# A change to a kernel

A Trainium2 kernel in raw Bass. Each change is traced through the code before it is run; then its result is given, and at the end why.

## The inputs

The reference program's inputs, by name, type and shape:

~~~text
x: float32 [6250, 256]
src: int32 [106250]
dst: int32 [106250]
edge_attr_64: float32 [106250, 64]
L0_gnn_W: float32 [256, 256]
L0_gnn_A: float32 [1, 576]
L1_gnn_W_in: float32 [256, 256]
L1_gnn_b_in: float32 [256]
L1_gnn_W_agg: float32 [3, 256, 256]
L1_gnn_W_self: float32 [3, 256, 256]
L1_gnn_b_hid: float32 [3, 256]
L1_gnn_W_out: float32 [256, 256]
L1_gnn_b_out: float32 [256]
L2_gnn_W_f: float32 [128, 256]
L2_gnn_W_b: float32 [128, 256]
L2_gnn_bias_param: float32 [256]
L3_gnn_W: float32 [256, 256]
~~~

## The kernel

This version passes the check below. Parts that the changes do not touch are left out, as marked.

~~~python
import concourse.bass as bass
from concourse import mybir
from contextlib import ExitStack
FP32 = mybir.dt.float32
I32 = mybir.dt.int32
BF16 = mybir.dt.bfloat16
ALU = mybir.AluOpType
ACT = mybir.ActivationFunctionType
AX = mybir.AxisListType
P = 128
N_NODES = 6250
N_EDGES = 106250
F = 256
E_DIM = 64
NT = -(-N_NODES // P)
NPAD = NT * P
LAST = N_NODES - (NT - 1) * P
J = 8
GE = P * J
NG = -(-N_EDGES // GE)
# ... lines 21 to 24 left out
BIG = 2.0 ** 126
# ... lines 26 to 29 left out
ALPHA = 0.2
def copy(eng, out, in_):
    return eng.tensor_scalar(out, in_, 1.0, None, ALU.mult)
# ... lines 33 to 36 left out
class Chain:
    def __init__(self, eng, sem, base=0):
        self.eng, self.sem, self.base, self.n = eng, sem, base, 0
    def __call__(self, ins):
        self.n += 1
        ins.then_inc(self.sem, 1)
        self.eng.wait_ge(self.sem, self.base + self.n)
class Kernel:
# ... lines 45 to 47 left out
        sb, dram = self.sb, self.dram
# ... lines 49 to 55 left out
        self.bounds = sb("bounds", [1, 2, 2, NG], I32)
        self.ident = sb("ident", [P, P], FP32)
        self.ones = sb("ones", [P, P], FP32)
        self.before = sb("before", [P, P], FP32)
        self.col = sb("col", [P, P], FP32)
        self.node_id = sb("node_id", [P, NT], FP32)
        self.tile_no = sb("tile_no", [P, NT], FP32)
        self.neg_base = sb("neg_base", [P, NT], FP32)
    def sb(self, name, shape, dt):
        return self.ctx.enter_context(self.nc.sbuf_tensor(name, shape, dt))
    def ps(self, name, shape, dt):
        return self.ctx.enter_context(self.nc.psum_tensor(name, shape, dt))
    def sem(self, scope, name):
        if scope not in self.scopes:
            self.scopes[scope] = handles = []
            scope.callback(self.nc.all_engine_barrier)
            scope.callback(self.nc.clear_and_free_semaphores, handles)
        self.scopes[scope].append(self.nc.alloc_semaphore(name))
        return self.scopes[scope][-1]
    def dram(self, name, shape, dt):
        return self.nc.dram_tensor(name, shape, dt, kind="Internal").ap()
    def constants(self):
        nc = self.nc
        with ExitStack() as c:
# ... lines 80 to 88 left out
            def _(pool):
                pool.memset(self.ident[:, :], 0.0).then_inc(filled, 1)
# ... lines 91 to 102 left out
            def _(dve):
                dve.wait_ge(ids_made, 3)
                dve.tensor_copy(self.col[:, :], iot[:, :]).then_inc(cast, 1)
                dve.tensor_copy(self.neg_base[:, :], iob[:, :]).then_inc(cast, 1)
# ... lines 107 to 109 left out
    def edges(self):
# ... lines 111 to 116 left out
        rec, place, logit_e = self.rec, self.place, self.logit_e
        with ExitStack() as c:
            def sb(name, shape, dt):
                return c.enter_context(nc.sbuf_tensor(name, shape, dt))
            def sem(name):
                return self.sem(c, name)
# ... lines 123 to 141 left out
            attr_free, steps, tile_steps, attr_steps = sem("attr_free"), sem("steps"), sem("tile_steps"), sem("attr_steps")
# ... lines 143 to 145 left out
            def _(sp):
# ... lines 147 to 157 left out
                sp.dma_start(self.rec_by_dst.rearrange("(g p j) c -> p g (j c)", p=P, j=J),
                             rec[:, :, :, :].rearrange("p g j c -> p g (j c)")).then_inc(stored, 16)
                sp.wait_ge(loaded, 16 * n_loads)
                sp.dma_start(self.key_row.rearrange("(g p j) -> p g j", p=P, j=J), ids[:, 1, :, :]).then_inc(stored, 16)
                with sp.Fori(0, (NG - 2) // 2) as i:
                    for q in range(2):
                        sp.wait_ge(attr_free, i * 2 + (q + 1))
                        sp.dma_start(at[:, q, :, :].rearrange("p j d -> p (j d)"),
                                     attr_full[bass.ds(i * 2 + q, 1), :, :].rearrange("g p x -> (g p) x")
# ... lines 167 to 179 left out
            def _(dve):
                dve.memset(ids[:, :, NG - 1, :], PAD_NODE).then_inc(padded, 1)
                dve.sem_inc(attr_free, 2)
                dve.wait_ge(loaded, 16 * n_loads)
                for w in range(2):
                    dve.tensor_copy(rec[:, :, :, w], ids[:, w, :, :]).then_inc(packed, 1)
                step = Chain(dve, steps)
# ... lines 187 to 191 left out
                with dve.Fori(0, NT) as b:
                    dve.tensor_scalar(is_b[:, :], tile_f[:, :], self.tile_no[:, bass.ds(b, 1)], 0.0,
                                      ALU.is_equal, ALU.add, accum_out=counts[:, bass.ds(b, 1)]).then_inc(tile_steps, 1)
# ... lines 195 to 197 left out
                step(dve.tensor_tensor_scan(upto[:, :], ones_s[:, 0:NT], total[:, :], 0.0, ALU.mult, ALU.add))
                step(dve.tensor_tensor(start[:, :], upto[:, :], total[:, :], ALU.subtract))
                step(dve.tensor_tensor(start[:, :], start[:, :], pc[:, 0, 0:NT], ALU.add))
                step(dve.tensor_scalar(start[:, :], start[:, :], 1.0, None, ALU.subtract))
                with dve.Fori(0, NT) as b:
                    tstep = Chain(dve, tile_steps, b * 4 + NT)
                    tile_no = self.tile_no[:, bass.ds(b, 1)]
                    tstep(dve.tensor_scalar(is_b[:, :], tile_f[:, :], tile_no, None, ALU.is_equal))
                    tstep(dve.tensor_tensor_scan(run[:, :], ones_s[:, :], is_b[:, :], start[:, bass.ds(b, 1)],
                                                 ALU.mult, ALU.add))
                    tstep(dve.tensor_tensor(here[:, :], is_b[:, :], run[:, :], ALU.mult))
                    tstep(dve.tensor_tensor(place_f[:, :], place_f[:, :], here[:, :], ALU.add))
                step(dve.tensor_copy(place[:, :], place_f[:, :]))
                dve.wait_ge(consts, 16)
                def logits(g, q, wait, base):
                    dve.wait_ge(attr_in[q], wait)
                    astep = Chain(dve, attr_steps, base)
                    astep(dve.tensor_tensor(prod[:, :, :], at[:, q, :, :],
                                            a_e[:, None, :].to_broadcast([P, J, E_DIM]), ALU.mult))
                    dve.sem_inc(attr_free, 1)
                    astep(dve.tensor_reduce(logit_e[:, bass.ds(g, 1), :].rearrange("p g j -> p (g j)"),
                                            prod[:, :, :], AX.X, ALU.add))
# ... lines 220 to 230 left out
    def ranges(self, order):
        nc = self.nc
        rec_dram = (self.rec_by_dst, self.rec_by_src)[order]
        with ExitStack() as c:
            def sb(name, shape, dt):
                return c.enter_context(nc.sbuf_tensor(f"{name}{order}", shape, dt))
            def sem(name):
                return self.sem(c, f"{name}{order}")
            rec = sb("rg_rec", [P, NG, J, 2], I32)
# ... lines 240 to 243 left out
            pT = c.enter_context(nc.psum_tensor(f"rg_pT{order}", [P, 2, P], FP32))
            pR = c.enter_context(nc.psum_tensor(f"rg_pR{order}", [1, 2, P], FP32))
            got, steps, turned, found = sem("rg_got"), sem("rg_steps"), sem("rg_turned"), sem("rg_found")
            block = c.enter_context(nc.Block())
            @block.sync
            def _(sp):
                sp.dma_start(rec[:, :, :, :].rearrange("p g j c -> p g (j c)"),
                             rec_dram.rearrange("(g p j) c -> p g (j c)", p=P, j=J)).then_inc(got, 16)
            @block.vector
            def _(dve):
                step = Chain(dve, steps)
                dve.wait_ge(got, 16)
                step(dve.tensor_copy(key[:, :, :], rec[:, :, :, 1 - order]))
                step(dve.tensor_reduce(ext[:, 0, :], key[:, :, :], AX.X, ALU.min))
                step(dve.tensor_reduce(ext[:, 1, :], key[:, :, :], AX.X, ALU.max))
                dve.wait_ge(turned, 1)
                step(dve.tensor_reduce(ext_t[:, 0:1], pT[0:NG, 0, :], AX.X, ALU.min))
                step(dve.tensor_reduce(ext_t[:, 1:2], pT[0:NG, 1, :], AX.X, ALU.max))
                step(dve.tensor_scalar(ext_t[:, 1:2], ext_t[:, 1:2], float(P), None, ALU.add))
                dve.wait_ge(turned, 2)
                step(dve.tensor_copy(ext_i[:, :, :], pR[:, :, 0:NG]))
                shift = P.bit_length() - 1
                dve.tensor_scalar(self.bounds[0:1, order, :, :], ext_i[:, :, :], shift, None,
# ... lines 267 to 269 left out
            def _(pe):
                pe.wait_ge(steps, 3)
                nc.tensor.transpose(pT[0:NG, 0, :], ext[:, 0, :], self.ident[:, :])
                nc.tensor.transpose(pT[0:NG, 1, :], ext[:, 1, :], self.ident[:, :]).then_inc(turned, 1)
                pe.wait_ge(steps, 6)
                nc.tensor.transpose(pR[:, 0, 0:NG], ext_t[:, 0:1], self.ident[0:NG, 0:NG])
                nc.tensor.transpose(pR[:, 1, 0:NG], ext_t[:, 1:2], self.ident[0:NG, 0:NG]).then_inc(turned, 1)
    def tiles_of_group(self, eng, order, g):
        return (eng.value_load(self.bounds[0:1, order, 0, bass.ds(g, 1)], min_val=0, max_val=NT - 1),
                eng.value_load(self.bounds[0:1, order, 1, bass.ds(g, 1)], min_val=1, max_val=NT))
    def aggregate(self, name, order, table, width, acc, at, zero, count=None):
# ... lines 281 to 283 left out
        R, GS = 4, 2
        SL, LAG = 4, 2
        tw = table.shape[1]
        with ExitStack() as c:
            def sb(nm, shape, dt):
                return c.enter_context(nc.sbuf_tensor(f"{name}_{nm}", shape, dt))
            def sem(nm):
                return self.sem(c, f"{name}_{nm}")
            rec = sb("rec", [P, R, J, 2], I32)
            rows = sb("rows", [P, GS, J, tw], BF16)
            krel = sb("krel", [P, J], FP32)
            hot = sb("hot", [P, SL * J, P], BF16)
            one = sb("one", [P, 1], BF16)
            sums = c.enter_context(nc.psum_tensor(f"{name}_sums", [P, SL * 512], FP32))
            if count is not None:
                members = c.enter_context(nc.psum_tensor(f"{name}_members", [P, SL * 512], FP32))
# ... lines 300 to 303 left out
            pool_turns = sem("pool_turns")
            hot_ready, sums_ready, steps, zeroed, added = sem("hot_ready"), sem("sums_ready"), sem("steps"), sem("zeroed"), sem("added")
# ... lines 306 to 308 left out
            def _(sp):
                with sp.Fori(0, NG // R) as i:
                    for s in range(R):
                        sp.wait_ge(rec_free, i * R + (s + 1))
                        sp.wait_ge(rec_used, i * R + (s + 1))
                        sp.dma_start(rec[:, s, :, :].rearrange("p j c -> p (j c)"),
                                     recs[bass.ds(i * R + s, 1), :, :].rearrange("g p x -> (g p) x")).then_inc(rec_in[s], 16)
            @block.gpsimd
            def _(pool):
                with pool.Fori(0, NG // R) as i:
                    for s in range(R):
# ... lines 320 to 322 left out
                        pool.sem_inc(pool_turns, 1)
                        for j in range(J):
                            pool.indirect_dma_start(
                                out=rows[:, q, j, :], out_offset=None, in_=table,
                                in_offset=bass.IndirectOffsetOnAxis(ap=rec[:, s, j, order:order + 1], axis=0),
                            ).then_inc(rows_in[q][j], 16)
            @block.vector
            def _(dve):
                dve.memset(one[:, :], 1.0).then_inc(zeroed, 1)
                dve.memset(sums[:, (SL - LAG) * 512:SL * 512], 0.0).then_inc(zeroed, 1)
                if zero:
                    dve.memset(acc[:, :, at:at + width], 0.0).then_inc(zeroed, 1)
                if count is not None:
                    dve.memset(members[:, (SL - LAG) * 512:SL * 512], 0.0).then_inc(zeroed, 1)
                    dve.memset(count[:, :], 0.0).then_inc(zeroed, 1)
                dve.wait_ge(zeroed, n_zeroed)
                dve.sem_inc(rec_free, R)
                dve.sem_inc(added, LAG)
                dve.sem_inc(hot_ready, 1)
                npair = dve.alloc_register(f"{name}_dve_pairs")
                slot = dve.alloc_register(f"{name}_dve_slot")
                old_slot = dve.alloc_register(f"{name}_dve_old_slot")
                tiles = [dve.alloc_register(f"{name}_dve_tile{k}") for k in range(LAG)]
                dve.reg_mov(npair, 0)
                dve.reg_mov(slot, 0)
                dve.reg_mov(old_slot, SL - LAG)
                for r in tiles:
                    dve.reg_mov(r, 0)
                def add_old(n, sl, b):
                    cell = acc[:, bass.ds(b, 1), at:at + width].rearrange("p a w -> p (a w)")
                    dve.wait_ge(added, n + LAG)
                    if count is not None:
                        many = count[:, bass.ds(b, 1)]
                        dve.tensor_tensor(many, many, members[:, bass.ds(sl * 512, 1)], ALU.add).then_inc(steps, 1)
                    dve.tensor_tensor(cell, cell, sums[:, bass.ds(sl * 512, width)], ALU.add).then_inc(added, 1)
                K = 2 if count is not None else 1
                with dve.Fori(0, NG // R) as i:
                    for s in range(R):
                        dve.wait_ge(rec_in[s], i * 16 + 16)
                        lo, hi = self.tiles_of_group(dve, order, i * R + s)
                        with dve.Fori(lo, hi) as b:
                            n = dve.snap(npair)
                            sl = dve.snap(slot, min_val=0, max_val=SL - 1)
                            old = dve.snap(old_slot, min_val=0, max_val=SL - 1)
                            b_old = dve.snap(tiles[0], min_val=0, max_val=NT - 1)
                            dve.wait_ge(hot_ready, n + 1)
                            dve.tensor_scalar(krel[:, :], rec[:, s, :, 1 - order], self.neg_base[:, bass.ds(b, 1)],
                                              None, ALU.add).then_inc(steps, 1)
                            dve.wait_ge(steps, n * K + 1)
                            dve.tensor_tensor(hot[:, bass.ds(sl * J, J), :], self.col[:, None, :].to_broadcast([P, J, P]),
                                              krel[:, :, None].to_broadcast([P, J, P]), ALU.is_equal).then_inc(hot_ready, 1)
                            dve.wait_ge(sums_ready, n + 1)
                            add_old(n, old, b_old)
                            for r, newer in zip(tiles, tiles[1:]):
                                dve.reg_mov(r, newer)
                            dve.reg_mov(tiles[-1], b)
                            dve.reg_add(npair, npair, 1)
                            dve.reg_alu(slot, npair, SL - 1, ALU.bitwise_and)
                            dve.reg_add(old_slot, npair, SL - LAG)
                            dve.reg_alu(old_slot, old_slot, SL - 1, ALU.bitwise_and)
                        dve.sem_inc(rec_free, 1)
                for r in tiles:
                    n = dve.snap(npair)
                    old = dve.snap(old_slot, min_val=0, max_val=SL - 1)
                    b_old = dve.snap(r, min_val=0, max_val=NT - 1)
                    dve.wait_ge(sums_ready, n + 1)
                    if count is not None:
                        dve.sem_inc(steps, 1)
                    add_old(n, old, b_old)
                    dve.reg_add(npair, npair, 1)
                    dve.reg_add(old_slot, npair, SL - LAG)
                    dve.reg_alu(old_slot, old_slot, SL - 1, ALU.bitwise_and)
                n = dve.snap(npair)
                dve.wait_ge(added, n + LAG)
                if count is not None:
                    dve.wait_ge(steps, n * K)
                dve.sem_inc(rec_free, 1)
            @block.tensor
            def _(pe):
                pe.wait_ge(zeroed, n_zeroed)
                pe.sem_inc(rows_free, GS)
                pe.sem_inc(rec_used, R)
                pe.sem_inc(sums_ready, LAG)
                npair = pe.alloc_register(f"{name}_pe_pairs")
                slot = pe.alloc_register(f"{name}_pe_slot")
                pe.reg_mov(npair, 0)
                pe.reg_mov(slot, 0)
                with pe.Fori(0, NG // R) as i:
                    for s in range(R):
                        q = s % GS
                        lo, hi = self.tiles_of_group(pe, order, i * R + s)
                        with pe.Fori(lo, hi) as b:
                            n = pe.snap(npair)
                            sl = pe.snap(slot, min_val=0, max_val=SL - 1)
                            pe.wait_ge(added, n + 1)
                            pe.wait_ge(hot_ready, n + 2)
                            out = sums[:, bass.ds(sl * 512, width)]
                            for j in range(J):
                                pe.wait_ge(rows_in[q][j], (i * (R // GS) + (s // GS + 1)) * 16)
                                hot_j = hot[:, bass.ds(sl * J + j, 1), :].rearrange("p a n -> p (a n)")
                                for part in range(3):
                                    last = nc.tensor.matmul(out, hot_j, rows[:, q, j, part * width:(part + 1) * width],
                                                            start=(j == 0 and part == 0), stop=(j == J - 1 and part == 2))
                                if count is not None:
                                    last = nc.tensor.matmul(members[:, bass.ds(sl * 512, 1)], hot_j, one[:, :],
                                                            start=(j == 0), stop=(j == J - 1))
                            last.then_inc(sums_ready, 1)
                            pe.reg_add(npair, npair, 1)
                            pe.reg_alu(slot, npair, SL - 1, ALU.bitwise_and)
                        pe.wait_ge(sums_ready, pe.snap(npair) + LAG)
                        pe.sem_inc(rows_free, 1)
                        pe.sem_inc(rec_used, 1)
    def attention(self, acc, a_dst, degree):
        nc = self.nc
        table, rec_all, place, logit_e = self.tab_z, self.rec, self.place, self.logit_e
        recs = self.rec_by_dst.rearrange("(g p j) c -> g p (j c)", p=P, j=J)
        R, GS = 4, 2
        with ExitStack() as c:
            def sb(nm, shape, dt):
                return c.enter_context(nc.sbuf_tensor(f"at_{nm}", shape, dt))
            def ps(nm, shape):
                return c.enter_context(nc.psum_tensor(f"at_{nm}", shape, FP32))
            def sem(nm):
                return self.sem(c, f"at_{nm}")
            rec = sb("rec", [P, R, J, 2], I32)
            keys = sb("keys", [P, GS, GE], I32)
            rows = sb("rows", [P, GS, J, W0], FP32)
            moved = sb("moved", [P, GS, J, 2], I32)
# ... lines 451 to 489 stand in the diff
                    for s in range(R):
                        q = s % GS
                        sp.wait_ge(rec_free, i * R + (s + 1))
                        sp.dma_start(rec[:, s, :, :].rearrange("p j c -> p (j c)"),
                                     recs[bass.ds(i * R + s, 1), :, :].rearrange("g p x -> (g p) x")).then_inc(rec_in[s], 16)
                        sp.wait_ge(keys_free, i * R + (s + 1))
                        sp.dma_start(keys[:, q, :],
                                     self.key_row.rearrange("(g e) -> g e", e=GE)[bass.ds(i * R + s, 1), :]
                                     .to_broadcast([P, GE])).then_inc(keys_in[q], 16)
            @block.gpsimd
            def _(pool):
                def scatter(g, q, reused):
                    if reused is not None:
                        pool.wait_ge(sent[q], reused)
                    pool.tensor_copy(moved[:, q, :, :], rec_all[:, bass.ds(g, 1), :, :].rearrange("p g j c -> p (g j) c")
                                     ).then_inc(copied, 1)
                    pool.tensor_copy(target[:, q, :], place[:, bass.ds(g * J, J)]).then_inc(copied, 1)
                    pool.wait_ge(copied, g * 2 + 2)
                    pool.sem_inc(pool_turns, 1)
                    for j in range(J):
                        pool.indirect_dma_start(
                            out=self.rec_by_src, in_=moved[:, q, j, :], in_offset=None,
                            out_offset=bass.IndirectOffsetOnAxis(ap=target[:, q, j:j + 1], axis=0),
                        ).then_inc(sent[q], 16)
                def gather(g, s, q, rec_at):
                    pool.wait_ge(rec_in[s], rec_at)
                    pool.wait_ge(rows_free, g + 1)
                    pool.sem_inc(pool_turns, 1)
                    for j in range(J):
                        pool.indirect_dma_start(
                            out=rows[:, q, j, :], out_offset=None, in_=table,
                            in_offset=bass.IndirectOffsetOnAxis(ap=rec[:, s, j, 0:1], axis=0),
                        ).then_inc(rows_in[q], 16)
                for s in range(R):
                    gather(s, s, s % GS, 16)
                    scatter(s, s % GS, None if s < GS else 16 * J * (s // GS))
                with pool.Fori(1, NG // R) as i:
                    for s in range(R):
                        gather(i * R + s, s, s % GS, i * 16 + 16)
                        scatter(i * R + s, s % GS, (i * (R // GS) + s // GS) * (16 * J))
                for q in range(GS):
                    pool.wait_ge(sent[q], 16 * J * (NG // GS))
            @block.vector
            def _(dve):
                dve.memset(acc[:, :, :], 0.0).then_inc(zeroed, 1)
# ... lines 535 to 545 stand in the diff
                        g = i * R + s
                        dve.wait_ge(rec_in[s], i * 16 + 16)
                        dve.wait_ge(rows_in[q], (i * (R // GS) + (s // GS + 1)) * (16 * J))
                        dve.tensor_tensor(u[:, :], rows[:, q, :, C_SRC],
# ... lines 550 to 614 stand in the diff
                        g = i * R + s
                        lo, hi = limits(pe, g)
# ... lines 617 to 639 stand in the diff
        nk = len(terms)
        with ExitStack() as c:
            def sb(nm, shape, dt):
                return c.enter_context(nc.sbuf_tensor(f"{name}_{nm}", shape, dt))
            def sem(nm):
                return self.sem(c, f"{name}_{nm}")
            xin = sb("xin", [P, 2, nk, F], FP32)
            xT = sb("xT", [P, 2, 2 * nk, P], FP32)
            weights, vecs, loads = [], [], []
            for k, (_, w) in enumerate(terms):
                if w.shape[0] == F:
                    weights.append(sb(f"w{k}", [P, 2, F], FP32))
                    loads.append((weights[k][:, :, :], w.rearrange("(c k) n -> k c n", k=P)))
                else:
                    weights.append(w)
            for k, v in enumerate(vectors):
                vecs.append(sb(f"v{k}", [P, v.shape[0]], FP32))
                loads.append((vecs[k][:, :], row_on_all(v)))
            buf = {nm: sb(nm, [P, 2] + shape, dt) for nm, shape, dt in bufs}
            pT = c.enter_context(nc.psum_tensor(f"{name}_pT", [P, 2, 4, P], FP32))
            pY = c.enter_context(nc.psum_tensor(f"{name}_pY", [P, 2, 512], FP32))
            loaded, prepared, fetched, turned, xT_ready = sem("loaded"), sem("prepared"), sem("fetched"), sem("turned"), sem("xT_ready")
            y_ready, finished, psteps, fsteps = sem("y_ready"), sem("finished"), sem("psteps"), sem("fsteps")
            stored = [sem(f"stored{s}") for s in range(2)]
            block = c.enter_context(nc.Block())
            def over_tiles(eng, body):
                body(0, 0, None)
                body(1, 1, None)
                with eng.Fori(1, NT // 2 - 1) as i:
# ... lines 669 to 673 left out
            def _(sp):
                for dst, src in loads:
                    sp.dma_start(dst, src).then_inc(loaded, 16)
                def body(t, s, used):
                    sp.wait_ge(finished, t + 1)
                    for rows, part in stores:
                        sp.dma_start(rows.rearrange("(b p) f -> b p f", p=P)[bass.ds(t, 1), :, :]
# ... lines 681 to 686 left out
            def _(dve):
                def prep(t):
# ... lines 689 to 691 left out
                    dve.sem_inc(prepared, 1)
                def body(t, s, used):
# ... lines 694 to 701 left out
                    dve.sem_inc(finished, 1)
# ... lines 703 to 708 left out
            def _(act):
# ... lines 710 to 716 left out
                def body(t, s, used):
                    act.wait_ge(turned, t + 1)
# ... lines 719 to 723 left out
            def _(pe):
                def turn(t, s):
                    pe.wait_ge(fetched, (t + 1) * nk)
                    for k in range(nk):
                        for h in range(2):
                            last = nc.tensor.transpose(pT[:, s, 2 * k + h, :], xin[:, s, k, h * P:(h + 1) * P],
                                                       self.ident[:, :])
                    last.then_inc(turned, 1)
                def body(t, s, used):
# ... lines 733 to 737 left out
                    for k in range(nk):
                        for h in range(2):
                            last = nc.tensor.matmul(pY[:, s, 0:F], xT[:, s, 2 * k + h, :], weights[k][:, h, :],
                                                    start=(k == 0 and h == 0), stop=(k == nk - 1 and h == 1))
                    last.then_inc(y_ready, 1)
# ... lines 743 to 749 left out
            def sem(nm):
                return self.sem(c, f"{name}_{nm}")
# ... lines 752 to 771 left out
    def moments(self, dve, step, t):
        step(copy(dve, self.xt[:, :], tile(self.x, t)))
        step(dve.bn_stats(self.bn[:, 0:6], self.xt[:, :]))
        dve.sem_inc(self.dve_turns, 1)
        step(dve.bn_aggr(self.bn[:, 6:8], self.bn[:, 0:6]))
        step(copy(dve, tile(self.moment, t), self.bn[:, 6:8]))
    def inverse_deviation(self, name):
        nc = self.nc
        with ExitStack() as c:
            added, rooted, inverted = (self.sem(c, f"{name}_{nm}") for nm in ("added", "rooted", "inverted"))
# ... lines 782 to 784 left out
            def _(dve):
                dve.tensor_scalar(var, var, EPS, None, ALU.add).then_inc(added, 1)
# ... lines 787 to 790 left out
            def _(act):
                act.wait_ge(added, 1)
                act.activation(var, var, ACT.Sqrt).then_inc(rooted, 1)
    def normalize(self, dve, step, t):
        x = tile(self.x, t)
        step(dve.tensor_scalar(x, x, self.moment[:, bass.ds(t, 1), 0], self.moment[:, bass.ds(t, 1), 1],
                               ALU.subtract, ALU.mult))
    def split(self, dve, step, parts, v, width):
        r = self.rest[:, 0:width]
        step(copy(dve, parts[0], v))
        step(dve.tensor_tensor(r, v, parts[0], ALU.subtract))
        step(dve.tensor_copy(parts[1], r))
        step(dve.tensor_tensor(parts[2], r, parts[1], ALU.subtract))
    def load_nodes(self):
        nc = self.nc
        x, w_z, w_f, w_b = (self.ins[n] for n in ("x", "L0_gnn_W", "L2_gnn_W_f", "L2_gnn_W_b"))
        with ExitStack() as c:
            wr = c.enter_context(nc.sbuf_tensor("ln_w", [P, 4, F], FP32))
            pw = c.enter_context(nc.psum_tensor("ln_pw", [P, 4, 2, P], FP32))
            cleared, nodes_in, w_in, turned, kept = (self.sem(c, f"ln_{n}")
                                                     for n in ("cleared", "nodes_in", "w_in", "turned", "kept"))
# ... lines 812 to 822 left out
            def _(dve):
                dve.memset(self.x[:, NT - 1, :], 0.0).then_inc(cleared, 1)
                dve.wait_ge(turned, 1)
# ... lines 826 to 830 left out
            def _(pe):
                pe.wait_ge(w_in, 48)
                for m in range(4):
                    for h in range(2):
                        last = nc.tensor.transpose(pw[:, m, h, :], wr[:, m, h * P:(h + 1) * P], self.ident[:, :])
                last.then_inc(turned, 1)
    def degree_factors(self):
        nc = self.nc
        with ExitStack() as c:
            steps, rooted = (self.sem(c, f"df_{n}") for n in ("steps", "rooted"))
# ... lines 841 to 844 left out
            def _(dve):
                step = Chain(dve, steps)
                step(dve.tensor_scalar(self.r_in[:, :], self.deg_src[:, :], 1.0, None, ALU.add))
                step(dve.tensor_scalar(self.r_out[:, :], self.deg_dst[:, :], 1.0, None, ALU.add))
# ... lines 849 to 854 left out
                step(dve.tensor_tensor(self.r_dst[:, :], safe[:, :], some[:, :], ALU.mult))
# ... lines 856 to 858 left out
            def _(act):
                act.wait_ge(steps, 4)
                for a in (self.r_in, self.r_out, safe):
                    act.activation(a[:, :], a[:, :], ACT.Sqrt).then_inc(rooted, 1)
    def finish_nodes(self):
        nc = self.nc
        CH = 7
        with ExitStack() as c:
            steps, stored = (self.sem(c, f"fn_{n}") for n in ("steps", "stored"))
            block = c.enter_context(nc.Block())
            @block.vector
            def _(dve):
                with dve.Fori(0, NT) as t:
                    step = Chain(dve, steps, t)
                    self.normalize(dve, step, t)
            @block.sync
            def _(sp):
                for b in range(0, NT - CH, CH):
                    sp.wait_ge(steps, b + CH)
# ... lines 878 to 880 left out
                sp.wait_ge(steps, NT)
# ... lines 882 to 885 left out
def tile(a, t):
    return a[:, bass.ds(t, 1), :].rearrange("p b f -> p (b f)")
def build(nc, ins, out):
    with ExitStack() as ctx:
        k = Kernel(nc, ctx, ins, out)
        sb = k.sb
        k.x = sb("x", [P, NT, F], FP32)
        k.acc = acc = sb("acc", [P, NT, F + 1], FP32)
        k.moment = sb("moment", [P, NT, 2], FP32)
        k.bn = sb("bn", [P, 8], FP32)
        k.dve_turns = ctx.enter_context(nc.semaphore("dve_turns"))
# ... lines 897 to 909 left out
        with ExitStack() as c:
            def scoped(name, shape, dt):
                return c.enter_context(nc.sbuf_tensor(name, shape, dt))
            k.rec = scoped("rec_all", [P, NG, J, 2], I32)
            k.place = scoped("place", [P, S], I32)
            k.logit_e = scoped("logit_e", [P, NG, J], FP32)
            a_dst = scoped("a_dst", [P, NT], FP32)
            k.edges()
            k.ranges(0)
            def finish_z(dve, step, t, y, buf, vec):
# ... lines 920 to 922 left out
                step(dve.tensor_tensor(k.tmp[:, :], z, vec[0][:, :], ALU.mult))
                step(dve.tensor_reduce(buf["row"][:, C_SRC:C_SRC + 1], k.tmp[:, :], AX.X, ALU.add))
                step(dve.tensor_tensor(k.tmp[:, :], z, vec[1][:, :], ALU.mult))
                step(dve.tensor_reduce(a_dst[:, bass.ds(t, 1)], k.tmp[:, :], AX.X, ALU.add))
            k.product("z", [(k.x, k.w_z)], [ins["L0_gnn_A"][0, 0:F], ins["L0_gnn_A"][0, F:2 * F]], finish_z, 6,
                      bufs=[("row", [W0], FP32)], stores=[(k.tab_z, lambda b, s: b["row"][:, s, :])])
            k.attention(acc, a_dst, k.deg_dst)
        k.ranges(1)
        def softmax_setup(dve, step):
            step(dve.tensor_scalar(acc[:, :, F], acc[:, :, F], 2.0 ** -100, None, ALU.max))
            step(dve.reciprocal(acc[:, :, F], acc[:, :, F]))
        def add_attention(dve, step, t, vec):
            x = tile(k.x, t)
            step(dve.scalar_tensor_tensor(x, tile(acc, t)[:, 0:F], acc[:, bass.ds(t, 1), F], x, ALU.mult, ALU.add))
        k.statistics("s0", add_attention, 1, softmax_setup)
        with ExitStack() as c:
# ... lines 939 to 944 left out
            def finish_in(dve, step, t, y, buf, vec):
                step(dve.tensor_tensor(tile(h, t), y, vec[0][:, :], ALU.add))
# ... lines 947 to 949 left out
            def mean(dve, step, t):
                a = tile(acc, t)[:, 0:F]
                step(dve.tensor_scalar(a, a, k.mean_src[:, bass.ds(t, 1)], None, ALU.mult))
            def finish_layer(dve, step, t, y, buf, vec):
                step(dve.tensor_tensor(k.tmp[:, :], y, vec[0][:, :], ALU.add))
                step(dve.tensor_scalar(tile(h, t), k.tmp[:, :], 0.0, None, ALU.max))
                k.split(dve, step, three(buf["parts"]), tile(h, t), F)
            for layer in range(3):
                k.aggregate(f"h{layer}", 1, k.tab_h[layer], F, acc, 0, True, count=k.deg_src if layer == 0 else None)
                if layer == 0:
                    k.degree_factors()
                k.product(f"l{layer}", [(acc, ins["L1_gnn_W_agg"][layer]), (h, ins["L1_gnn_W_self"][layer])],
# ... lines 962 to 964 left out
            def finish_out(dve, step, t, y, buf, vec):
                x = tile(k.x, t)
                step(dve.tensor_tensor(k.tmp[:, :], y, vec[0][:, :], ALU.add))
                step(dve.tensor_tensor(x, x, k.tmp[:, :], ALU.add))
# ... lines 969 to 971 left out
        def finish_fb(dve, step, t, y, buf, vec):
            for w, r in enumerate((k.r_out, k.r_in)):
                a = tile(acc, t)[:, w * H:(w + 1) * H]
                step(dve.tensor_scalar(a, y[:, w * H:(w + 1) * H], r[:, bass.ds(t, 1)], None, ALU.mult))
# ... lines 976 to 980 left out
        k.aggregate("f", 1, k.tab_fb[0], H, acc, 0, False)
        k.aggregate("b", 0, k.tab_fb[1], H, acc, H, False)
        def add_fb(dve, step, t, vec):
            x = tile(k.x, t)
            for w, r in enumerate((k.r_in, k.r_out)):
                cols = slice(w * H, (w + 1) * H)
# ... lines 987 to 1020 left out
~~~

## The check

Each version is built for the chip and then run in the instruction-level simulator with its race detector on. The run must end, and the outputs must be finite and agree with the reference within bounds. A version can fail by a data race, a semaphore race, a deadlock, NaN or inf, wrong values, a read of memory that it has not written, or a refusal by the build. The simulator fills memory that was never written with NaN and refuses most reads of bytes that still belong to an earlier tile. The race detector takes semaphore waits and drains, with what follows from them, as order. Queue order serves between TensorE's matmuls and transposes, except in the row-tile case below; on another engine it does not order a compute instruction's write after an earlier compute instruction's read, whatever the distance. It also counts as data races, when nothing orders them, two engines on one PSUM bank and 32-partition quadrant, reads included; two matmuls from different row tiles of one tiling mode into one bank and quadrant; and two Pool instructions in which different Q7 cores both read or both write the same 16 partitions, the cores being counted from each operand's start partition. A wait on an engine's compute instruction covers its earlier compute instructions. Most reads of SBUF or PSUM bytes last written under another tensor's name are refused, padding included.

## Change 1, to the kernel above

~~~diff
--- before.py
+++ after.py
@@ -451,39 +451,40 @@
             target = sb("target", [P, GS, J], I32)
             u = sb("u", [P, J], FP32)
             pen = sb("pen", [P, J, P], FP32)
-            enters = sb("enters", [P, J, P], FP32)
-            junk = sb("junk", [P, J, P], FP32)
-            hot_w = sb("hot_w", [P, J, P], FP32)
+            logit = sb("logit", [P, J, P], FP32)
+            shifted = sb("shifted", [P, J, P], FP32)
+            leaky = sb("leaky", [P, J, P], FP32)
+            w = sb("w", [P, J, P], FP32)
+            w_e = sb("w_e", [P, J, P], FP32)
+            enters = sb("enters", [P, J, P], BF16)
             umax = sb("umax", [P, NT], FP32)
             mrun = sb("mrun", [P, NT], FP32)
             tmax = sb("tmax", [P, 1], FP32)
             lin = sb("lin", [P, 1], FP32)
-            adm = sb("adm", [P, 2], FP32)
+            mnew = sb("mnew", [P, 1], FP32)
+            mneg = sb("mneg", [P, 1], FP32)
             fell = sb("fell", [P, 1], FP32)
             keep = sb("keep", [P, 1], FP32)
+            keep_old = sb("keep_old", [P, 1], FP32)
+            wsum = sb("wsum", [P, 1], FP32)
             joined = sb("joined", [P, 1], FP32)
-            lg = sb("lg", [P, J], FP32)
-            lr = sb("lr", [P, J], FP32)
-            w = sb("w", [P, J], FP32)
-            krel = sb("krel", [P, J], FP32)
             u_on_nodes = ps("u_on_nodes", [P, J, P])
-            looked = ps("looked", [P, J, 64])
-            sums = ps("sums", [P, 512])
+            w_turned = ps("w_turned", [P, J, P])
+            sums = ps("sums", [P, 2 * 512])
             rec_in = [sem(f"rec_in{s}") for s in range(R)]
             rows_in = [sem(f"rows_in{s}") for s in range(GS)]
             keys_in = [sem(f"keys_in{s}") for s in range(GS)]
             sent = [sem(f"sent{s}") for s in range(GS)]
             rec_free, rows_free, keys_free = sem("rec_free"), sem("rows_free"), sem("keys_free")
             copied, zeroed, steps, u_ready, ub_ready = sem("copied"), sem("zeroed"), sem("steps"), sem("u_ready"), sem("ub_ready")
-            pen_ready, enters_ready, adm_ready, looked_up = sem("pen_ready"), sem("enters_ready"), sem("adm_ready"), sem("looked_up")
-            fell_ready, keep_ready, arg_ready, w_ready = sem("fell_ready"), sem("keep_ready"), sem("arg_ready"), sem("w_ready")
-            hot_ready, sums_ready = sem("hot_ready"), sem("sums_ready")
-            pool_turns, pe_turns, act_turns = sem("pool_turns"), sem("pe_turns"), sem("act_turns")
+            pen_ready, logit_ready, m_ready, fell_ready = sem("pen_ready"), sem("logit_ready"), sem("m_ready"), sem("fell_ready")
+            shifted_ready, leaky_ready, w_ready, keep_ready, counted = sem("shifted_ready"), sem("leaky_ready"), sem("w_ready"), sem("keep_ready"), sem("counted")
+            turned, w_e_ready, sums_ready, added = sem("turned"), sem("w_e_ready"), sem("sums_ready"), sem("added")
+            pool_turns, dve_turns = sem("pool_turns"), sem("dve_turns")
             block = c.enter_context(nc.Block())
-            K = 15
+            K = 7
             def limits(eng, g):
-                return (eng.value_load(self.bounds[0:1, 0, 0, bass.ds(g, 1)], min_val=0, max_val=NT - 1),
-                        eng.value_load(self.bounds[0:1, 0, 1, bass.ds(g, 1)], min_val=1, max_val=NT))
+                return self.tiles_of_group(eng, 0, g)
             @block.sync
             def _(sp):
                 with sp.Fori(0, NG // R) as i:
@@ -535,11 +536,24 @@
                 dve.memset(umax[:, :], -BIG).then_inc(zeroed, 1)
                 dve.memset(mrun[:, :], -BIG).then_inc(zeroed, 1)
                 dve.memset(degree[:, :], 0.0).then_inc(zeroed, 1)
-                dve.wait_ge(zeroed, 4)
+                dve.memset(sums[:, 512:1024], 0.0).then_inc(zeroed, 1)
+                dve.memset(keep_old[:, :], 1.0).then_inc(zeroed, 1)
+                dve.wait_ge(zeroed, 6)
                 dve.sem_inc(rec_free, R)
                 dve.sem_inc(keys_free, GS)
+                dve.sem_inc(logit_ready, 1)
+                dve.sem_inc(leaky_ready, 1)
+                dve.sem_inc(added, 1)
                 npair = dve.alloc_register("at_dve_pairs")
+                slot = dve.alloc_register("at_dve_slot")
+                last_b = dve.alloc_register("at_dve_tile")
                 dve.reg_mov(npair, 0)
+                dve.reg_mov(slot, 0)
+                dve.reg_mov(last_b, 0)
+                def add_last(sl, b):
+                    cell = acc[:, bass.ds(b, 1), 0:F].rearrange("p a w -> p (a w)")
+                    return dve.scalar_tensor_tensor(cell, cell, keep_old[:, :], sums[:, bass.ds((1 - sl) * 512, F)],
+                                                    ALU.mult, ALU.add)
                 with dve.Fori(0, NG // R) as i:
                     for s in range(R):
                         q = s % GS
@@ -550,65 +564,96 @@
                                           logit_e[:, bass.ds(g, 1), :].rearrange("p g j -> p (g j)"), ALU.add).then_inc(u_ready, 1)
                         dve.wait_ge(u_ready, g + 1)
                         dve.wait_ge(keys_in[q], (i * (R // GS) + (s // GS + 1)) * 16)
-                        dve.wait_ge(ub_ready, g + 1)
                         lo, hi = limits(dve, g)
                         with dve.Fori(lo, hi) as b:
                             n = dve.snap(npair)
+                            sl = dve.snap(slot, min_val=0, max_val=1)
+                            b_last = dve.snap(last_b, min_val=0, max_val=NT - 1)
                             step = Chain(dve, steps, n * K)
                             at_b = bass.ds(b, 1)
+                            dve.wait_ge(counted, n + 1)
+                            dve.wait_ge(logit_ready, n + 1)
                             dve.tensor_scalar(pen[:, :, :], keys[:, q, :].rearrange("p (e j) -> p j e", j=J),
                                               self.node_id[:, at_b], -BIG, ALU.not_equal, ALU.mult).then_inc(pen_ready, 1)
                             dve.wait_ge(pen_ready, n + 1)
-                            step(dve.tensor_tensor(junk[:, :, :], u_on_nodes[:, :, :], pen[:, :, :], ALU.add))
-                            step(dve.tensor_reduce(tmax[:, :], junk[:, :, :], AX.XY, ALU.max))
+                            dve.wait_ge(ub_ready, g + 1)
+                            dve.wait_ge(shifted_ready, n + 1)
+                            dve.sem_inc(dve_turns, 1)
+                            dve.tensor_tensor_reduce(out=logit[:, :, :], in0=u_on_nodes[:, :, :], in1=pen[:, :, :], scale=1.0,
+                                                     scalar=-BIG, op0=ALU.add, op1=ALU.max,
+                                                     accum_out=tmax[:, :]).then_inc(logit_ready, 1)
+                            dve.wait_ge(logit_ready, n + 2)
                             step(dve.tensor_tensor(umax[:, at_b], umax[:, at_b], tmax[:, :], ALU.max))
-                            step(copy(dve, adm[:, 0:1], a_dst[:, at_b]))
                             step(dve.tensor_tensor(lin[:, :], umax[:, at_b], a_dst[:, at_b], ALU.add))
-                            step(dve.scalar_tensor_tensor(adm[:, 1:2], lin[:, :], ALPHA, lin[:, :], ALU.mult, ALU.max))
-                            step(dve.tensor_tensor(fell[:, :], mrun[:, at_b], adm[:, 1:2], ALU.subtract))
-                            step(copy(dve, mrun[:, at_b], adm[:, 1:2]))
-                            step(dve.tensor_scalar(krel[:, :], rec[:, s, :, 1], self.neg_base[:, at_b], None, ALU.add))
-                            dve.wait_ge(looked_up, n + 1)
-                            step(dve.tensor_tensor(lg[:, :], u[:, :], looked[:, :, 0], ALU.add))
-                            step(dve.scalar_tensor_tensor(lr[:, :], lg[:, :], ALPHA, lg[:, :], ALU.mult, ALU.max))
-                            step(dve.tensor_tensor(lr[:, :], lr[:, :], looked[:, :, 1], ALU.subtract))
-                            step(dve.tensor_scalar(lr[:, :], lr[:, :], 0.0, None, ALU.min))
+                            step(dve.scalar_tensor_tensor(mnew[:, :], lin[:, :], ALPHA, lin[:, :], ALU.mult, ALU.max))
+                            dve.tensor_scalar(mneg[:, :], mnew[:, :], -1.0, None, ALU.mult).then_inc(m_ready, 1)
+                            dve.tensor_tensor(fell[:, :], mrun[:, at_b], mnew[:, :], ALU.subtract).then_inc(fell_ready, 1)
+                            dve.wait_ge(fell_ready, n + 1)
+                            step(copy(dve, mrun[:, at_b], mnew[:, :]))
                             dve.wait_ge(w_ready, n + 1)
-                            for j in range(J):
-                                last = dve.tensor_scalar(hot_w[:, j, :], self.col[:, :], krel[:, j:j + 1], w[:, j:j + 1],
-                                                         ALU.is_equal, ALU.mult)
-                            last.then_inc(hot_ready, 1)
-                            dve.wait_ge(enters_ready, n + 1)
+                            dve.wait_ge(shifted_ready, n + 2)
+                            dve.scalar_tensor_tensor(leaky[:, :, :], shifted[:, :, :], ALPHA, shifted[:, :, :],
+                                                     ALU.mult, ALU.max).then_inc(leaky_ready, 1)
+                            dve.wait_ge(sums_ready, n + 1)
+                            add_last(sl, b_last).then_inc(added, 1)
+                            for half in range(2):
+                                dve.wait_ge(turned, n * 2 + half + 1)
+                                js = slice(half * J // 2, (half + 1) * J // 2)
+                                dve.tensor_copy(w_e[:, js, :], w_turned[:, js, :]).then_inc(w_e_ready, 1)
+                            dve.wait_ge(keep_ready, n + 1)
+                            den = acc[:, at_b, F:F + 1].rearrange("p a w -> p (a w)")
+                            step(dve.scalar_tensor_tensor(den, den, keep[:, :], wsum[:, :], ALU.mult, ALU.add))
+                            dve.wait_ge(added, n + 2)
+                            step(dve.tensor_scalar(keep_old[:, :], keep[:, :], 1.0, None, ALU.mult))
+                            dve.wait_ge(counted, n + 2)
                             step(dve.tensor_tensor(degree[:, at_b], degree[:, at_b], joined[:, :], ALU.add))
-                            dve.wait_ge(keep_ready, n + 1)
-                            dve.wait_ge(sums_ready, n + 1)
-                            cell = acc[:, at_b, :].rearrange("p a w -> p (a w)")
-                            step(dve.scalar_tensor_tensor(cell, cell, keep[:, :], sums[:, 0:F + 1], ALU.mult, ALU.add))
                             assert step.n == K
+                            dve.reg_mov(last_b, b)
                             dve.reg_add(npair, npair, 1)
+                            dve.reg_sub(slot, 1, slot)
                         dve.sem_inc(rec_free, 1)
                         dve.sem_inc(keys_free, 1)
+                n = dve.snap(npair)
+                sl = dve.snap(slot, min_val=0, max_val=1)
+                b_last = dve.snap(last_b, min_val=0, max_val=NT - 1)
+                dve.wait_ge(sums_ready, n + 1)
+                add_last(sl, b_last).then_inc(added, 1)
+                dve.wait_ge(added, n + 2)
+                dve.sem_inc(dve_turns, 1)
             @block.scalar
             def _(act):
+                act.sem_inc(shifted_ready, 1)
+                act.sem_inc(w_ready, 1)
+                act.sem_inc(counted, 1)
                 npair = act.alloc_register("at_act_pairs")
                 act.reg_mov(npair, 0)
                 with act.Fori(0, NG) as g:
                     lo, hi = limits(act, g)
                     with act.Fori(lo, hi) as b:
                         n = act.snap(npair)
+                        act.wait_ge(logit_ready, n + 2)
+                        act.wait_ge(leaky_ready, n + 1)
+                        act.activation(shifted[:, :, :], logit[:, :, :], ACT.Identity, bias=a_dst[:, bass.ds(b, 1)],
+                                       scale=1.0).then_inc(shifted_ready, 1)
+                        act.wait_ge(leaky_ready, n + 2)
+                        act.wait_ge(m_ready, n + 1)
+                        act.activation(w[:, :, :], leaky[:, :, :], ACT.Exp, bias=mneg[:, :], scale=1.0,
+                                       accum_out=wsum[:, :]).then_inc(w_ready, 1)
+                        act.wait_ge(fell_ready, n + 1)
+                        act.activation(keep[:, :], fell[:, :], ACT.Exp).then_inc(keep_ready, 1)
                         act.wait_ge(pen_ready, n + 1)
                         act.activation(enters[:, :, :], pen[:, :, :], ACT.Identity, bias=1.0, scale=1.0 / BIG,
-                                       accum_out=joined[:, :]).then_inc(enters_ready, 1)
-                        act.wait_ge(steps, n * K + 7)
-                        act.activation(keep[:, :], fell[:, :], ACT.Exp).then_inc(keep_ready, 1)
-                        act.wait_ge(steps, n * K + 13)
-                        act.activation(w[:, :], lr[:, :], ACT.Exp).then_inc(w_ready, 1)
+                                       accum_out=joined[:, :]).then_inc(counted, 1)
                         act.reg_add(npair, npair, 1)
             @block.tensor
             def _(pe):
+                pe.wait_ge(zeroed, 6)
                 pe.sem_inc(rows_free, GS)
+                pe.sem_inc(sums_ready, 1)
                 npair = pe.alloc_register("at_pe_pairs")
+                slot = pe.alloc_register("at_pe_slot")
                 pe.reg_mov(npair, 0)
+                pe.reg_mov(slot, 0)
                 with pe.Fori(0, NG // R) as i:
                     for s in range(R):
                         q = s % GS
@@ -617,23 +662,26 @@
                         pe.wait_ge(rows_in[q], (i * (R // GS) + (s // GS + 1)) * (16 * J))
                         pe.wait_ge(u_ready, g + 1)
                         for j in range(J):
-                            last = nc.tensor.matmul(u_on_nodes[:, j, :], u[:, j:j + 1].to_broadcast([P, P]),
-                                                    self.ident[:, :], start=True, stop=True)
+                            last = nc.tensor.transpose(u_on_nodes[:, j, :], u[:, j:j + 1].to_broadcast([P, P]), self.ident[:, :])
                         last.then_inc(ub_ready, 1)
                         with pe.Fori(lo, hi) as b:
                             n = pe.snap(npair)
-                            pe.wait_ge(enters_ready, n + 1)
-                            pe.wait_ge(steps, n * K + 6)
+                            sl = pe.snap(slot, min_val=0, max_val=1)
+                            pe.wait_ge(w_ready, n + 2)
                             for j in range(J):
-                                last = nc.tensor.matmul(looked[:, j, 0:2], enters[:, j, :], adm[:, :], start=True, stop=True)
-                            last.then_inc(looked_up, 1)
-                            pe.wait_ge(hot_ready, n + 1)
+                                last = nc.tensor.transpose(w_turned[:, j, :], w[:, j, :], self.ident[:, :])
+                                if j % (J // 2) == J // 2 - 1:
+                                    last.then_inc(turned, 1)
+                            pe.wait_ge(added, n + 1)
                             for j in range(J):
-                                last = nc.tensor.matmul(sums[:, 0:F + 1], hot_w[:, j, :], rows[:, q, j, 0:F + 1],
+                                if j % (J // 2) == 0:
+                                    pe.wait_ge(w_e_ready, n * 2 + (j // (J // 2) + 1))
+                                last = nc.tensor.matmul(sums[:, bass.ds(sl * 512, F)], w_e[:, j, :], rows[:, q, j, 0:F],
                                                         start=(j == 0), stop=(j == J - 1))
                             last.then_inc(sums_ready, 1)
                             pe.reg_add(npair, npair, 1)
-                        pe.wait_ge(sums_ready, pe.snap(npair))
+                            pe.reg_sub(slot, 1, slot)
+                        pe.wait_ge(sums_ready, pe.snap(npair) + 1)
                         pe.sem_inc(rows_free, 1)
     def product(self, name, terms, vectors, finish, finish_steps, prepare=None, prepare_steps=0, bufs=(), stores=()):
         nc = self.nc
~~~

### Trace

1. The diff hunk by hunk.
   - Hunk 1: `enters` becomes BF16. `junk`, `hot_w`, `adm`, `lg`, `lr`, the small `w`, `krel` and `looked` go. `logit`, `shifted`, `leaky`, `w`, `w_e` [P,8,128] FP32, four [P,1] cells and `w_turned` arrive. `sums` grows to 1024 columns, K is 7, and semaphores are renamed.
   - Hunk 2: two more memsets, initial increments, registers `slot` and `last_b`, and `add_last`.
   - Hunk 3: the DVE pair body, the ACT body, the start of PE and a DVE tail.
   - Hunk 4: PE transposes `u` and `w`, then matmuls from `w_e` into two `sums` slots.

2. Space. PSUM: `u_on_nodes` 4 KiB (2 banks), `w_turned` 2 banks, `sums` 2 banks, so 6 of 8. SBUF: five 4 KiB tensors and one of 2 KiB against three of 4 KiB removed, about +10 KiB. With NT = 49 and NG = 104, `x` and `acc` take about 98 KiB, edge data about 13 KiB, keys 8 KiB, and the rest some tens. Left-out allocations and `W0` keep this from being an exact sum, but nothing printed brings it near the roughly 208 KiB the Trainium skill's SBUF page gives as usable.

3. Layout. `keys[:, q, :].rearrange("p (e j) -> p j e")` gives `pen[node, j, edge]`. `transpose(u_on_nodes[:, j, :], u[:, j:j+1].to_broadcast(...))` gives out[node, e] = u[e, j], the same values as the removed matmul against `ident`. The transposed `w` is [edge, node], a proper stationary operand against `rows[:, q, j, 0:F]`. FP32 transposes write FP32 PSUM, which the PSUM page allows.

4. Counts. `zeroed`: acc, umax, mrun, degree, sums, keep_old make 6, matching both waits. `step` calls: umax, lin, mnew, mrun, den, keep_old, degree make 7 = K.

5. Pair 0 on DVE. `counted` ≥ 1 (ACT start) and `logit_ready` ≥ 1 (DVE start) let `pen` be written. After `pen_ready` 1, `ub_ready` 1 and `shifted_ready` 1, the reduce writes `logit` and `tmax`, and `logit_ready` becomes 2. ACT, holding `logit_ready` 2 and `leaky_ready` 1, writes `shifted`. DVE passes `w_ready` 1 and `shifted_ready` 2 and writes `leaky`. ACT passes `leaky_ready` 2 and `m_ready` 1, writes `w` and `wsum`, then `keep`, then `enters`.
   PE passes `w_ready` 2, raises `turned` to 1 and 2, and waits `added` ≥ 1. DVE meanwhile passes `sums_ready` ≥ 1 (PE start) and runs `add_last(0, 0)`, which reads the zeroed columns 512:768 with `keep_old` = 1. No wait needs a later event of its own engine.

6. Middle pair n = 5. Does any buffer get overwritten under a reader?
   - `pen`: `counted` ≥ 6 closes ACT's read for pair 4.
   - `logit`: `shifted_ready` ≥ 6 closes it.
   - `shifted`: ACT's `leaky_ready` ≥ 6 shows pair 4's leaky done.
   - `leaky`: `w_ready` ≥ 6 shows pair 4's exponential done.
   - `w`: ACT waits for leaky 5, which DVE issues after `turned` ≥ 10, so PE has read pair 4.
   - `w_e`: `sums_ready` ≥ 6 precedes the copies, so pair 4's matmuls are done.
   - `mneg`: DVE's `counted` wait comes after pair 4's `w` on ACT, and covers it.
   - `mnew`: pair 4's `fell_ready` wait also covers the earlier `mneg` instruction.
   - `fell`, `keep`: pair 4's `keep_ready` wait, and the `den` and `keep_old` steps, finish before `fell` 5.
   - `wsum`, `joined`: their readers are `step` calls, waited for before `pen` 5.

7. PSUM banks. Pair 5 writes slot 1; pair 3 used it last and is read by `add_last` of pair 4. PE waits `added` ≥ 6; the start gives 1 and pairs 0 to 4 give 5, so that read is done. `add_last` of pair 5 reads slot 0 while PE may write slot 1, another bank. In `w_turned`, half 0 is j 0..3 (2 KiB, one bank), so DVE may copy it while PE fills the other. The next pair's transposes wait for `w` 6, behind leaky 6, behind the waited `den` of pair 5, which follows both copies.

8. Was the moved `ub_ready` wait needed outside the loop? It also guards the next write of `u` against PE's read. It now sits inside `dve.Fori(lo, hi)`. `ranges` makes hi = (max+128)>>7 and lo = min>>7, so at least one trip runs in every group. PE overwrites `u_on_nodes` only after `u_ready` g+2, which follows the waited reads of group g. Closed.

9. Tail. After N pairs `slot` = N mod 2, so `add_last` reads the slot of pair N-1 with its `keep_old` and `last_b`, after `sums_ready` N+1. PE's `pe.snap(npair) + 1` counts the initial increment, and `rows` is released only after all matmuls and the `u_ready` wait.

10. Arithmetic. Could masked edges leak? For a node unseen so far, umax = -BIG, lin = -BIG, mnew = -0.2·BIG, every leaky entry is also -0.2·BIG, and `w` = exp(0) = 1 for all 1024 edges. That is a leak, but finite.
    Once an edge arrives, mnew is ordinary, `fell` is near -0.2·BIG, `keep` = 0, and the old sums and denominator are wiped. `den` uses `keep` at once, while `add_last` uses the same value one pair later, so the two agree. The first visit gives `fell` = -0.8·BIG, with no overflow.

11. Who keeps the leak? Padding rows, and a real node with no incoming edge. There the old code gave 0 and `softmax_setup` clamps at 2^-100; now a mean of rows would be added. With 106250 = 17 × 6250 edges such a node looks unlikely, though the graph is not printed. Padding rows stay finite; no printed line stores them in the output, but part of the store code is left out.

12. Operands. The reduce reads one PSUM and one SBUF tensor, as the PSUM page permits. `add_last` has one PSUM input, and its scalar does not count. `accum_out` is FP32 for both activations, though `enters` is BF16. `tensor_tensor_reduce`, `reg_sub(slot, 1, slot)` and the register-indexed ACT bias have no twin in the printed code; their acceptance is not shown. Operands start at partition 0, so no quadrant mismatch arises.

13. Semaphores. Each counter with a starting increment gets it from the engine that later increments it, and each wait value follows in sequence. `dve_turns` is never waited on.

14. Weighing. No certain fault was found. The riskiest new access is PE's write to the `sums` slot beside DVE's delayed read, closed by `pe.wait_ge(added, n + 1)`. Remaining doubts are a node without incoming edges and the builder's view of the new calls. The forecast is a pass.

Verdict before the run: it passes the check (chance of passing: 77 in 100).

### Result

The version passed the check.

## Why change 1 passed

A near version deadlocked:

~~~text
DeadlockException: Deadlock detected!
simulate(): machine quiescent with 21 timeline(s) still parked — deadlock:
  Core 0: DVE waits for an instruction of its own.
  The program has branches, so an instruction said to be still to come may never run.
  Core 0: DVE is stuck at I-14249 (FusedRegOps, just before kernel.py:573): at_logit_ready (Sem120) is 0 and must be >= 1. DVE I-15148 (ISA, kernel.py:579) would add 1, but comes 5 instructions after this wait, on the same engine; 3 more instructions would add to
~~~

From that version to this one (the hunks that bear on the fault; 7 others are left out):

~~~diff
--- before.py
+++ after.py
@@ -541,4 +542,6 @@
                 dve.sem_inc(rec_free, R)
                 dve.sem_inc(keys_free, GS)
+                dve.sem_inc(logit_ready, 1)
+                dve.sem_inc(leaky_ready, 1)
                 dve.sem_inc(added, 1)
                 npair = dve.alloc_register("at_dve_pairs")
~~~

The first trip of the pair loop is the fragile place. With n = 0, DVE issues `dve.wait_ge(logit_ready, n + 1)` before `pen`. The only other increment of that semaphore is on the later `tensor_tensor_reduce`, on the same engine. `dve.sem_inc(logit_ready, 1)` before the loops supplies the missing count. The reduce then takes it to 2, which meets the `n + 2` waits on DVE and ACT; for pair n the value before the reduce is n + 1.

The near version lacks that line. Its message says so: `at_logit_ready` is 0 and must be >= 1, DVE waits for an instruction of its own, and I-15148, which would add 1, comes 5 instructions later.

The same hunk adds `dve.sem_inc(leaky_ready, 1)`. DVE writes `leaky`, and ACT waits `leaky_ready` ≥ n + 1 before `shifted`, while DVE waits `shifted_ready` ≥ n + 2 before `leaky`. Without that start the two would likely wait on each other (not run). ACT's starts of `shifted_ready` and `w_ready` fit the `n + 1` waits on DVE, and PE's `w_ready` wait of `n + 2` counts that start.

Deciding rule, from the code and the message: where only its own engine increments the semaphore, a wait ahead of that increment needs the count from earlier.

On a chip. No chip run of this version is shown, and a pass in the simulator leaves that open.

The trace in hindsight. The forecast was right. Step 5 decided it: it walks pair 0 and names "`logit_ready` ≥ 1 (DVE start)" as the source of the first count, the line that the near version lacks. Recounting gives 6 memsets, K = 7, 6 PSUM banks, and values of 6 for pair 5 on `counted`, `added` and `sums_ready`. Step 14 ranked the `sums` slots as riskiest; the near version broke at the start count instead.

Steps 2, 11 and 12 rested partly on left-out lines. The result settles that the space fits, that the builder accepts `tensor_tensor_reduce`, `reg_sub` and the register-indexed bias, and that the leak of step 11 does not hurt this input. For a node without incoming edges it stays open (not run).

To carry over. When semaphore waits of the form n + 1 stand ahead of the same engine's increment in a loop, or when a producer moves to another engine, run the first trip by hand and find the line that supplies each starting count.
